# A change to a kernel

A Trainium2 kernel in raw Bass. Each change is traced through the code before it is run; then its result is given, and at the end why.

## The inputs

From the reference program:

~~~python
kernel_name = 'mk_recurrent_d1_jaxref_r8_f075e5'
~~~

The reference program's inputs, by name, type and shape:

~~~text
L0_attn_x: float32 [2, 1024, 128]
L0_attn_W_in: float32 [384, 128]
L0_attn_conv_w: float32 [192, 4]
L0_attn_conv_b: float32 [192]
L0_attn_W_gates: float32 [384, 192]
L0_attn_b_gates: float32 [384]
L0_attn_forget_base: float32 [192]
L0_attn_W_out: float32 [128, 192]
L0_ffn_Wqkv: float32 [6, 128, 3072]
L0_ffn_q_scale: float32 [6, 64]
L0_ffn_k_scale: float32 [6, 64]
L0_ffn_Wo: float32 [6, 1024, 128]
L0_ffn_ln_g: float32 [6, 128]
L0_ffn_ln_b: float32 [6, 128]
L0_ffn_W1: float32 [6, 128, 682]
L0_ffn_b1: float32 [6, 682]
L0_ffn_W2: float32 [6, 341, 128]
L0_ffn_b2: float32 [6, 128]
~~~

## The kernel

This version passes the check below. Parts that the changes do not touch are left out, as marked.

~~~python
import math
from contextlib import ExitStack
import numpy as np
import concourse.bass as bass
from concourse import mybir
F32 = mybir.dt.float32
I32 = mybir.dt.int32
ALU = mybir.AluOpType
ACT = mybir.ActivationFunctionType
AX = mybir.AxisListType
P = 128
B, SEQ, DIM = 2, 1024, 128
TILES = SEQ // P
HIDDEN, CONV_K = 192, 4
HID_LO, HID_HI = P, HIDDEN - P
DEPTH, HEADS, DH, WINDOW = 6, 16, 64, 32
INNER = HEADS * DH
HP = HEADS // 2
FF = int(DIM * 4 * 2 / 3)
FF_CHUNKS = [(c, min(P, FF - c)) for c in range(0, FF, P)]
QK_SCALE = 8.0
MASKED = -1e30
# ... lines 23 to 30 stand in the diff
def valid(step):
    return not isinstance(step, int) or 0 <= step < STEPS
def qn_order(i):
    order = []
# ... lines 35 to 48 stand in the diff
    for b in range(B):
        if valid(i - 2):
            order += [("probs", b, f) for f in range(2)]
        if valid(i - 1):
            order += [("qk", b, f) for f in range(4)]
    return order
def pv_order(i):
    order = []
# ... lines 57 to 63 stand in the diff
    if isinstance(i, int):
        n = sum(len(order(k)) for k in range(i)) + order(i).index(what)
        return n % 2, n // 2 + 1
    full = order(LOOP)
    n = sum(len(order(k)) for k in range(LOOP)) + full.index(what)
    return n % 2, (i - LOOP) * (len(full) // 2) + (n // 2 + 1)
def exists(order, i, what):
    return not isinstance(i, int) or (i >= 0 and what in order(i))
def build(nc, a):
    with ExitStack() as ctx:
        def sb(name, shape, dt=F32):
            return ctx.enter_context(nc.sbuf_tensor(name, shape, dt))
        def sem(name):
            return ctx.enter_context(nc.semaphore(name))
        x = sb("x", [P, B, 1 + SEQ])
        xmid = sb("xmid", [P, B, 1 + SEQ])
# ... lines 80 to 86 left out
def recurrent_branch(nc, a, x, branch, ident, eps_col, s_const):
    with ExitStack() as ctx:
        def sb(name, shape, dt=F32):
            return ctx.enter_context(nc.sbuf_tensor(name, shape, dt))
        def sem(name):
            return ctx.enter_context(nc.semaphore(name))
# ... lines 93 to 129 left out
        with nc.Block() as block:
# ... lines 131 to 239 left out
            def _(act):
# ... lines 241 to 257 left out
                for g in range(3):
                    s.activation(sig_in[:, g, :], ps[:, 2 * g:2 * g + 2, :].rearrange("p a b -> p (a b)"), ACT.Sigmoid,
                                 bias=par[:, g // 2, 6:7], scale=1.0).then_inc(s_i, 1)
# ... lines 261 to 272 left out
            def _(pe):
# ... lines 274 to 289 left out
                def from_y(c0):
                    for half in range(2):
                        cols = slice(half * COLS, (half + 1) * COLS)
# ... lines 293 to 309 left out
                for b in range(B):
                    hi = slice(HID_HI * b, HID_HI * (b + 1))
                    for half in range(2):
                        cols = slice(half * COLS, (half + 1) * COLS)
# ... lines 314 to 316 left out
def layers(nc, a, x, xmid, ident):
    with ExitStack() as ctx:
        def sb(name, shape, dt=F32):
            return ctx.enter_context(nc.sbuf_tensor(name, shape, dt))
        def sem(name):
            return ctx.enter_context(nc.semaphore(name))
        def per_stream(name, shape):
            return [sb(f"{name}{b}", shape) for b in range(B)]
        wqkv = sb("wqkv", [P, 3 * INNER])
# ... lines 326 to 332 stand in the diff
        first = sb("first", [P, TILES, WINDOW])
        centre_w = sb("centre_w", [P, P])
        mean_col = sb("mean_col", [P, 1])
        ones = sb("ones", [P, P])
        tab = sb("tab", [P, 4, DH])
        xs = per_stream("xs", [P, P])
        qk = per_stream("qk", [P, 2 * INNER])
# ... lines 340 to 350 left out
        pbd = sb("pbd", [P, HP, 2, 2, 2, WINDOW])
        oT = sb("oT", [P, HP, 2, 2 * WINDOW])
        fx, fc, fsq, fxn, diag = (sb(n, [P, B, P]) for n in ("fx", "fc", "fsq", "fxn", "diag"))
        hid = sb("hid", [P, len(FF_CHUNKS), B, P])
        ps_qn = [ctx.enter_context(nc.psum_tensor(f"ps_qn{i}", [P, COLS], F32)) for i in range(2)]
        ps_tr = [ctx.enter_context(nc.psum_tensor(f"ps_tr{i}", [P, COLS], F32)) for i in range(2)]
        ps_s = ctx.enter_context(nc.psum_tensor("ps_s", [P, HP, 2, 2 * WINDOW], F32))
        ps_pv = [ctx.enter_context(nc.psum_tensor(f"ps_pv{i}", [P, COLS], F32)) for i in range(2)]
        DOWN = slice(P, P + B * P)
# ... lines 360 to 366 stand in the diff
        def streams(name):
            return [sem(f"{name}{b}") for b in range(B)]
        tab_ready = sem("tab_ready")
        xs_ready, ss_sum, ss_ready, newton = map(streams, ("xs_ready", "ss_sum", "ss_ready", "newton"))
        rotated, added, qk_ready = map(streams, ("rotated", "added", "qk_ready"))
        v_carried, v_moved = map(streams, ("v_carried", "v_moved"))
        k_carried = streams("k_carried")
        s_full, s_read = sem("scores_filled"), sem("scores_read")
        max_ready, shifted, exp_ready, sum_ready, rec_ready, probs_ready = map(streams, (
            "max_ready", "shifted", "exp_ready", "sum_ready", "rec_ready", "probs_ready"))
        fx_ready, diag_ready, fxn_ready, gel_ready = map(sem, (
            "fx_ready", "diag_ready", "fxn_ready", "gelu_ready"))
        NEWTON = 11
        def layer_of(step):
            return step // TILES
        def cols(step, lead):
            return bass.ds((step % TILES) * P + lead, P)
        def at(step):
            return bass.ds(step % TILES, 1)
# ... lines 386 to 398 stand in the diff
                half(i, 1)
            with eng.Fori(LOOP, STEPS) as i:
                half(i, 0)
                half(i, 1)
            for i in range(STEPS, STEPS + DRAIN):
                half(i, 0)
                half(i, 1)
        with nc.Block() as block:
            @block.sync
            def _(sp):
                def load_wqkv(l, part):
                    c = slice(part * INNER, (part + 1) * INNER)
# ... lines 411 to 421 stand in the diff
                sp.dma_start(scales[:, :, :].rearrange("p l d -> p (l d)"), a["scales"].partition_broadcast(P)).then_inc(consts, 16)
# ... lines 423 to 429 stand in the diff
                        return
                    if isinstance(j, int) and j == 0:
                        sp.wait_ge(cleared, 1)
                    else:
                        wait_fill(sp, pv_full, pv_order, i, ("pv", b, 3))
                    sp.dma_start(v_back[b][0:WINDOW, :], v_own[b][P - WINDOW:P, :]).then_inc(v_carried[b], 16)
                    wait_fill(sp, qn_done, qn_order, j, ("qkv", b, 5))
                    sp.dma_start(v_back[b][WINDOW:P, :], v_new[b][0:P - WINDOW, :]).then_inc(v_moved[b], 16)
                    sp.wait_ge(v_carried[b], (j + 1) * 16)
                    sp.dma_start(v_own[b][:, :], v_new[b][:, :]).then_inc(v_moved[b], 16)
                def load_next_wqkv(l):
                    i = l * TILES + TILES - 1
                    wait_fill(sp, qn_full, qn_order, i, ("qkv", 1, 1))
                    load_wqkv(l + 1, 0)
                    move_v(i, 1)
                    wait_fill(sp, qn_full, qn_order, i, ("qkv", 1, 3))
                    load_wqkv(l + 1, 1)
                    wait_fill(sp, qn_full, qn_order, i, ("qkv", 1, 5))
# ... lines 448 to 478 stand in the diff
                def flat(t):
                    return t[:, :, :].rearrange("p b t -> p (b t)")
                def next_bank(i, what):
                    bank, n = fill(qn_order, i, what)
                    ring_free(pe, qn_done, bank, n)
                    return bank
                def qkv(i, b, chunks):
                    if not valid(i):
                        return
                    if 0 in chunks:
                        pe.wait_ge(xs_ready[b], i + 1)
                    pe.wait_ge(wqkv_in[chunks[0] // 2], (layer_of(i) + 1) * 16)
                    for c in chunks:
                        bank = next_bank(i, ("qkv", b, c))
                        mm(ps_qn[bank][:, :], xs[b][:, :], wqkv[:, c * COLS:(c + 1) * COLS],
                           start=True, stop=True).then_inc(qn_full[bank], 1)
                def transpose_probs(i, b):
                    j = i - 2
                    if not valid(j):
                        return
# ... lines 499 to 505 stand in the diff
                        last.then_inc(tr_full[bank], 1)
                def transpose_qk(i, b):
                    j = i - 1
                    if not valid(j):
                        return
                    for f in range(4):
# ... lines 512 to 518 stand in the diff
                        last.then_inc(tr_full[bank], 1)
                def scores(i, b):
                    j = i - 1
# ... lines 522 to 528 stand in the diff
                        wait_prev(pe, s_read, 2 * j, j)
                    for hp in range(HP):
                        for u in range(2):
                            for odd in range(2):
                                w = 2 * u + odd
                                last = mm(ps_s[64 * odd:64 * odd + 64, hp, u, :],
                                          qbd[:, hp, w, :, :].rearrange("p h q -> p (h q)"),
                                          kT[b][:, hp, WINDOW * w:WINDOW * (w + 2)], start=True, stop=True)
                    last.then_inc(s_full, 1)
                def probs_v(i, b):
                    j = i - 2
                    if not valid(j):
                        return
                    pe.wait_ge(v_moved[b], (j + 1) * 32)
# ... lines 543 to 549 stand in the diff
                            hp, odd = 2 * f + m // 2, m % 2
                            v = (v_own if odd else v_back)[b]
# ... lines 552 to 561 stand in the diff
                        pe.wait_ge(wo_in, (layer_of(j) + 1) * 16)
                        for f in (2, 3):
                            wait_fill(pe, pv_done, pv_order, i, ("pv", b, f))
# ... lines 565 to 583 stand in the diff
                        return
                    pe.wait_ge(fx_ready, n + 1)
                    bank = next_bank(i, "centre")
                    mm(ps_qn[bank][:, 0:B * P], centre_w[:, :], flat(fx), start=True, stop=True).then_inc(qn_full[bank], 1)
                def ffn_up(i, c):
                    m = i - 4
# ... lines 590 to 596 stand in the diff
                    mm(ps_qn[bank][0:w, 0:B * P], w1[:, r:r + w], flat(fxn), start=True, stop=True)
                    mm(ps_qn[bank][0:w, B * P:2 * B * P], w1[:, FF + r:FF + r + w], flat(fxn),
                       start=True, stop=True).then_inc(qn_full[bank], 1)
# ... lines 600 to 617 stand in the diff
            @block.scalar
            def _(act):
# ... lines 620 to 622 left out
                def evac_probs(i, b):
                    j = i - 2
                    if not valid(j):
                        return
                    pi, pb = before(i, b)
                    wait_fill(act, pv_full, pv_order, pi, ("pv", pb, 3))
# ... lines 629 to 639 stand in the diff
                    for c in chunks:
                        bank, n = fill(qn_order, i, ("qkv", b, c))
                        act.wait_ge(qn_full[bank], n)
                        if c < 4:
                            if c == 0:
                                wait_prev(act, added[b], i * 2, i)
                            f(qk[b][:, c * COLS:(c + 1) * COLS], ps_qn[bank][:, :], ACT.Copy)
                            if c == 0:
                                wait_prev(act, ss_sum[b], i, i)
                            f(sq[b][:, c * COLS:(c + 1) * COLS], ps_qn[bank][:, :], ACT.Square).then_inc(qn_done[bank], 1)
# ... lines 650 to 653 left out
                def evac_pv(i, b):
# ... lines 655 to 659 left out
                    for k in range(4):
                        bank, n = fill(pv_order, i, ("pv", b, k))
                        act.wait_ge(pv_full[bank], n)
                        for h in range(2):
                            rows = slice(DH * h, DH * (h + 1))
                            last = f(oT[rows, 2 * k:2 * k + 2, :, :].rearrange("p m a c -> p (m a) c"),
                                     ps_pv[bank][rows, :].rearrange("p (x h c) -> p x h c", h=2, c=DH)[:, :, h, :], ACT.Copy)
                        last.then_inc(pv_done[bank], 1)
                def evac_qk(i, b):
# ... lines 669 to 675 left out
                    for k in range(2):
                        bank, n = fill(tr_order, i, ("qk", b, k))
                        act.wait_ge(tr_full[bank], n)
                        for h in range(2):
# ... lines 680 to 692 stand in the diff
                    act.wait_ge(shifted[b], j + 1)
                    f(pr[b][:, :, :, :], pr[b][:, :, :, :], ACT.Exp, scale=QK_SCALE).then_inc(exp_ready[b], 1)
                def ffn_square(i):
# ... lines 696 to 698 left out
                    bank, k = fill(qn_order, i, "centre")
                    act.wait_ge(qn_full[bank], k)
                    if not (isinstance(n, int) and n == 0):
                        wait_fill(act, pv_done, pv_order, i - 1, ("out", 1))
                    f(fc[:, :, :].rearrange("p b t -> p (b t)"), ps_qn[bank][:, 0:B * P], ACT.Copy)
                    if not (isinstance(n, int) and n == 0):
                        wait_fill(act, pv_full, pv_order, i - 1, ("out", 0))
                    f(fsq[:, :, :].rearrange("p b t -> p (b t)"), ps_qn[bank][:, 0:B * P], ACT.Square).then_inc(qn_done[bank], 1)
                def ffn_gelu(i, c):
                    m = i - 4
                    if not valid(m):
                        return
# ... lines 711 to 736 stand in the diff
            def _(dve):
                v = nc.vector
                def shift_in(i, b):
                    if not valid(i):
                        return
                    if not (isinstance(i, int) and i == 0):
                        wait_fill(dve, qn_full, qn_order, i - 1, ("qkv", b, 5))
                    v.tensor_copy(xs[b][0:64, :], x[0:64, b, cols(i, 1)])
                    v.tensor_copy(xs[b][64:P, :], x[64:P, b, cols(i, 0)]).then_inc(xs_ready[b], 1)
# ... lines 746 to 759 left out
                def sine(s, b, k):
                    if not valid(s):
                        return
                    if b:
                        dve.wait_ge(added[0], 2 * s + k + 1)
                    elif not (isinstance(s, int) and s == 0):
                        dve.wait_ge(added[1], 2 * (s - 1) + k + 1)
                    dve.wait_ge(tab_ready, s + 1)
                    part = slice(k * INNER, (k + 1) * INNER)
                    swapped = qk[b][:, part].rearrange("p (h s d) -> p h s d", s=2, d=DH // 2)[:, :, ::-1, :]
                    v.tensor_tensor(t2[:, part].rearrange("p (h s d) -> p h s d", s=2, d=DH // 2), swapped,
                                    tab[:, 2 * k + 1:2 * k + 2, :].rearrange("p o (s d) -> p o s d", s=2)
                                    .broadcast_to([P, HEADS, 2, DH // 2]), ALU.mult).then_inc(rotated[b], 1)
                def cosine(s, b, k):
                    if not valid(s):
                        return
                    dve.wait_ge(rotated[b], 4 * s + 2 * k + 1)
                    src = qk[b][:, k * INNER:(k + 1) * INNER].rearrange("p (h d) -> p h d", d=DH)
                    v.tensor_tensor(src, src, tab[:, 2 * k:2 * k + 1, :].broadcast_to([P, HEADS, DH]),
                                    ALU.mult).then_inc(rotated[b], 1)
# ... lines 780 to 811 left out
                def masked(j, b):
# ... lines 813 to 816 left out
                    flat = pr[b][:, :, :, :].rearrange("p m u k -> p m (u k)")
                    v.tensor_tensor(flat, ps_s[:, :, :, :].rearrange("p m u k -> p m (u k)"),
                                    mask[:, at(j), :].broadcast_to([P, HP, P]), ALU.add).then_inc(s_read, 1)
                def maxima(j, b):
                    if not valid(j):
                        return
                    dve.wait_ge(s_read, 2 * j + b + 1)
                    v.tensor_reduce(rmax[b][:, :], pr[b][:, :, :, :].rearrange("p m u k -> p (m u) k"), AX.X,
                                    ALU.max).then_inc(max_ready[b], 1)
                def less_max(j, b):
                    if not valid(j):
                        return
                    dve.wait_ge(max_ready[b], j + 1)
                    rows = pr[b][:, :, :, :].rearrange("p m u k -> p (m u) k")
                    v.tensor_tensor(rows, rows, rmax[b][:, :].unsqueeze(2).broadcast_to([P, 2 * HP, 2 * WINDOW]),
                                    ALU.subtract).then_inc(shifted[b], 1)
                def row_sums(j, b):
                    if not valid(j):
                        return
                    dve.wait_ge(exp_ready[b], j + 1)
                    v.tensor_reduce(rsum[b][:, :], pr[b][:, :, :, :].rearrange("p m u k -> p (m u) k"), AX.X,
                                    ALU.add).then_inc(sum_ready[b], 1)
                def row_recips(j, b):
                    if not valid(j):
                        return
# ... lines 842 to 847 stand in the diff
                                           x[:, b, cols(j, 1)].rearrange("p (u a q) -> p a u q", u=2, a=2), ALU.add)
# ... lines 849 to 855 stand in the diff
                        if not (isinstance(n, int) and n == 0):
                            dve.wait_ge(newton[0], NEWTON * i)
                        last = v.tensor_scalar(ss[0][:, 2 * HEADS:], ps_pv[bank][:, VAR:VAR + B], LN_EPS, None, ALU.add)
# ... lines 859 to 867 stand in the diff
                        return
                    j, m = i - 3, i - 4
                    bank, k = fill(pv_order, i - 1, ("out", 1))
                    dve.wait_ge(pv_full[bank], k)
                    if valid(j):
                        last = residual(bank, j, 1)
                    if valid(m):
                        wait_fill(dve, qn_full, qn_order, i - 1, ("up", 2))
                        last = v.tensor_tensor(fxn[:, :, :].rearrange("p b t -> p (b t)"),
                                               fc[:, :, :].rearrange("p b t -> p (b t)"), ps_pv[bank][:, DOWN], ALU.mult)
# ... lines 878 to 885 stand in the diff
                    if not valid(n):
                        return
                    for b in range(B):
                        wait_fill(dve, pv_done, pv_order, i - 1, ("out", b))
                    if not (isinstance(n, int) and n == 0):
                        wait_fill(dve, qn_full, qn_order, i - 1, "centre")
                    v.tensor_copy(fx[0:64, :, :], xmid[0:64, :, cols(n, 1)])
                    v.tensor_copy(fx[64:P, :, :], xmid[64:P, :, cols(n, 0)]).then_inc(fx_ready, 1)
                def ffn_diag(i):
# ... lines 895 to 898 left out
                    if not (isinstance(n, int) and n == 0):
                        wait_fill(dve, pv_full, pv_order, i - 1, ("out", 1))
                    for s in range(B):
                        last = v.tensor_scalar(diag[:, s, :], ident[:, :], rinv[0][:, 2 * HEADS + s:2 * HEADS + s + 1], None,
                                               ALU.mult)
                    last.then_inc(diag_ready, 1)
                def ffn_gate(i, c):
                    m = i - 4
                    if not valid(m):
                        return
                    w = FF_CHUNKS[c][1]
# ... lines 910 to 916 stand in the diff
                        for k in ks:
# ... lines 918 to 978 stand in the diff
                    else:
# ... lines 980 to 996 left out
            def _(pool):
# ... lines 998 to 1005 left out
                def add(s, b, k):
                    if not valid(s):
                        return
                    wait_fill(pool, tr_full, tr_order, s, ("qk", b, 2))
                    wait_fill(pool, tr_full, tr_order, s, ("qk", b, 3))
                    pool.wait_ge(rotated[b], 4 * s + 2 * k + 2)
                    part = slice(k * INNER, (k + 1) * INNER)
                    g.tensor_tensor(qkr[b][:, part], qk[b][:, part], t2[:, part], ALU.add).then_inc(added[b], 1)
                def scale(s, b, k):
# ... lines 1015 to 1022 left out
                def scale_probs(j, b):
# ... lines 1024 to 1026 left out
                    rows = pr[b][:, :, :, :].rearrange("p m u k -> p (m u) k")
                    g.tensor_tensor(rows, rows, rrec[b][:, :].unsqueeze(2).broadcast_to([P, 2 * HP, 2 * WINDOW]),
                                    ALU.mult).then_inc(probs_ready[b], 1)
                def half(i, b):
                    s, j, other = (i, i - 1, 0) if b else (i - 1, i - 2, 1)
# ... lines 1032 to 1039 stand in the diff
                steps(pool, half)
def combine(nc, a, x, branch, ident):
    with ExitStack() as ctx:
        def sem(name):
            return ctx.enter_context(nc.semaphore(name))
        NT = B * TILES
# ... lines 1046 to 1049 left out
        xin_in, sig_ready, silu_ready, prod_ready, tr_full, sum_ready, out_sent = map(sem, (
# ... lines 1051 to 1085 left out
def rotary_constants():
# ... lines 1087 to 1093 left out
    scale = np.power(base[None, :], power[:, None]).astype(f)
# ... lines 1095 to 1125 left out
    small = np.zeros((DEPTH, P, SMALL), np.float32)
    small[:, :, SM_G], small[:, :, SM_B], small[:, :, SM_B2] = np.asarray(L0_ffn_ln_g), np.asarray(L0_ffn_ln_b), np.asarray(L0_ffn_b2)
    b1 = np.asarray(L0_ffn_b1)
# ... lines 1129 to 1145 left out
~~~

## The check

Each version is built for the chip and then run in the instruction-level simulator with its race detector on. The run must end, and the outputs must be finite and agree with the reference within bounds. A version can fail by a data race, a semaphore race, a deadlock, NaN or inf, wrong values, a read of memory that it has not written, or a refusal by the build. The simulator fills memory that was never written with NaN and refuses most reads of bytes that still belong to an earlier tile.

## Change 1, to the kernel above

~~~diff
--- before.py
+++ after.py
@@ -23,8 +23,8 @@
 LN_EPS = 1e-5
 NORM_FLOOR_SQ = 1e-24
 STEPS = DEPTH * TILES
-LOOP = 5
-DRAIN = 4
+LOOP = 6
+DRAIN = 5
 COLS = 512
 SM_G, SM_B, SM_B2, SM_VAL, SM_GATE = 0, 1, 2, 3, 6
 SMALL = 9
@@ -35,14 +35,16 @@
     for b in range(B):
         if valid(i):
             order += [("qkv", b, 0), ("qkv", b, 1)]
-        if b == 0 and valid(i - 4):
-            order += [("up", 0), ("up", 1)]
         if b == 0 and valid(i - 3):
             order += ["centre"]
-        if b == 0 and valid(i - 4):
+        if valid(i):
+            order += [("qkv", b, 2), ("qkv", b, 3)]
+        if b == 1 and valid(i - 4):
+            order += [("up", 0), ("up", 1)]
+        if valid(i):
+            order += [("qkv", b, 4), ("qkv", b, 5)]
+        if b == 1 and valid(i - 4):
             order += [("up", 2)]
-        if valid(i):
-            order += [("qkv", b, c) for c in range(2, 6)]
     return order
 def tr_order(i):
     order = []
@@ -57,7 +59,7 @@
     for b in range(B):
         if valid(i - 2):
             order += [("pv", b, f) for f in range(4)]
-        if valid(i - 2) or valid(i - 3) or (b == 0 and valid(i - 4)):
+        if valid(i - 2) or valid(i - 3) or (b == 0 and valid(i - 5)):
             order += [("out", b)]
     return order
 def fill(order, i, what):
@@ -326,7 +328,9 @@
         wo = sb("wo", [P, HP, DIM])
         w1 = sb("w1", [P, 2 * FF])
         w2 = sb("w2", [P, len(FF_CHUNKS), DIM])
-        small = sb("small", [P, SMALL])
+        ln_gb = sb("ln_gb", [P, SM_B2])
+        b2 = sb("b2", [P, 2])
+        b1 = sb("b1", [P, SMALL - SM_VAL])
         rot = sb("rot", [P, TILES, 4 * DH])
         scales = sb("scales", [P, DEPTH, 4 * DH])
         mask = sb("mask", [P, TILES, P])
@@ -360,7 +364,7 @@
         VAR = P + B * P
         consts, cleared, centre_ready = sem("consts_loaded"), sem("cleared"), sem("centre_w_ready")
         wqkv_in = [sem(f"w{n}_loaded") for n in "qkv"]
-        wo_in, ffn_in = sem("wo_loaded"), sem("ffn_loaded")
+        wo_in, gb_in, w1_in, w2_in, b2_in = map(sem, ("wo_loaded", "ln_gb_loaded", "w1_loaded", "w2_loaded", "b2_loaded"))
         qn_full, qn_done = [[sem(f"qn_{n}{i}") for i in range(2)] for n in ("filled", "evacuated")]
         tr_full, tr_done = [[sem(f"tr_{n}{i}") for i in range(2)] for n in ("filled", "evacuated")]
         pv_full, pv_done = [[sem(f"pv_{n}{i}") for i in range(2)] for n in ("filled", "evacuated")]
@@ -386,13 +390,13 @@
         def wait_prev(eng, semaphore, value, step):
             if not (isinstance(step, int) and step == 0):
                 eng.wait_ge(semaphore, value)
-        def wait_fill(eng, sems, order, i, what):
+        def wait_fill(eng, sems, order, i, what, per=1):
             if exists(order, i, what):
                 bank, n = fill(order, i, what)
-                eng.wait_ge(sems[bank], n)
-        def ring_free(eng, done, bank, count):
+                eng.wait_ge(sems[bank], n * per)
+        def ring_free(eng, done, bank, count, per=1):
             if not (isinstance(count, int) and count == 1):
-                eng.wait_ge(done[bank], count - 1)
+                eng.wait_ge(done[bank], (count - 1) * per)
         def steps(eng, half):
             for i in range(LOOP):
                 half(i, 0)
@@ -411,11 +415,17 @@
                     sp.dma_start(wqkv[:, c], a["Wqkv"][l, :, c]).then_inc(wqkv_in[part], 16)
                 def load_wo(l):
                     sp.dma_start(wo[:, :, :], a["Wo"][l, :, :].rearrange("(c p) n -> p c n", p=P)).then_inc(wo_in, 16)
-                def load_ffn(l):
-                    sp.dma_start(w1[:, :], a["W1"][l, :, :]).then_inc(ffn_in, 16)
-                    sp.dma_start(w2[:, 0:2, :], a["W2"][l, 0:2 * P, :].rearrange("(c p) n -> p c n", p=P)).then_inc(ffn_in, 16)
-                    sp.dma_start(w2[0:FF - 2 * P, 2, :], a["W2"][l, 2 * P:FF, :]).then_inc(ffn_in, 16)
-                    sp.dma_start(small[:, :], a["small"][l, :, :]).then_inc(ffn_in, 16)
+                def load_gb(l):
+                    sp.dma_start(ln_gb[:, :], a["small"][l, :, 0:SM_B2]).then_inc(gb_in, 16)
+                def load_w1(l):
+                    sp.dma_start(w1[:, :], a["W1"][l, :, :]).then_inc(w1_in, 16)
+                def load_b1(l):
+                    sp.dma_start(b1[:, :], a["small"][l, :, SM_VAL:SMALL]).then_inc(w1_in, 16)
+                def load_w2(l):
+                    sp.dma_start(w2[:, 0:2, :], a["W2"][l, 0:2 * P, :].rearrange("(c p) n -> p c n", p=P)).then_inc(w2_in, 16)
+                    sp.dma_start(w2[0:FF - 2 * P, 2, :], a["W2"][l, 2 * P:FF, :]).then_inc(w2_in, 16)
+                def load_b2(l):
+                    sp.dma_start(b2[:, :], a["small"][l, :, SM_B2:SM_B2 + 2]).then_inc(b2_in, 16)
                 for part in range(3):
                     load_wqkv(0, part)
                 sp.dma_start(rot[:, :, :], a["rot"]).then_inc(consts, 16)
@@ -423,7 +433,11 @@
                 sp.dma_start(mask[:, :, :], a["mask"]).then_inc(consts, 16)
                 sp.dma_start(first[:, :, :], a["first"]).then_inc(consts, 16)
                 load_wo(0)
-                load_ffn(0)
+                load_gb(0)
+                load_w1(0)
+                load_b1(0)
+                load_w2(0)
+                load_b2(0)
                 def move_v(i, b):
                     j = i - 1
                     if not valid(j):
@@ -448,31 +462,46 @@
                     load_wqkv(l + 1, 2)
                 for l in range(DEPTH + 1):
                     i = l * TILES
+                    again = 0 < l < DEPTH
                     for b in range(B):
                         move_v(i, b)
                     for b in range(B):
                         move_v(i + 1, b)
-                    if 0 < l < DEPTH:
+                    if again:
                         wait_fill(sp, pv_full, pv_order, i + 1, ("out", 1))
                         load_wo(l)
-                    if l < DEPTH:
-                        for b in range(B):
-                            move_v(i + 2, b)
-                        move_v(i + 3, 0)
-                        if l > 0:
-                            wait_fill(sp, pv_done, pv_order, i + 3, ("out", 0))
-                            load_ffn(l)
-                        move_v(i + 3, 1)
-                        for b in range(B):
-                            move_v(i + 4, b)
+                    for b in range(B):
+                        move_v(i + 2, b)
+                    if again:
+                        sp.wait_ge(fxn_ready, i)
+                        load_gb(l)
+                    for b in range(B):
+                        move_v(i + 3, b)
+                    if again:
+                        wait_fill(sp, qn_full, qn_order, i + 3, ("up", 2))
+                        load_w1(l)
+                        wait_fill(sp, qn_done, qn_order, i + 3, ("up", 2))
+                        load_b1(l)
+                    move_v(i + 4, 0)
+                    if again:
+                        wait_fill(sp, pv_full, pv_order, i + 4, ("out", 0))
+                        load_w2(l)
+                        wait_fill(sp, pv_done, pv_order, i + 4, ("out", 0))
+                        load_b2(l)
+                    move_v(i + 4, 1)
+                    if l == 0:
+                        for t in range(5, TILES - 1):
+                            for b in range(B):
+                                move_v(t, b)
+                    elif l < DEPTH:
                         with sp.Fori(5, TILES - 1) as t:
                             for b in range(B):
                                 move_v(i + t, b)
-                        move_v(i + TILES - 1, 0)
-                        if l < DEPTH - 1:
-                            load_next_wqkv(l)
-                        else:
-                            move_v(i + TILES - 1, 1)
+                    move_v(i + TILES - 1, 0)
+                    if l < DEPTH - 1:
+                        load_next_wqkv(l)
+                    else:
+                        move_v(i + TILES - 1, 1)
             @block.tensor
             def _(pe):
                 mm, tr = nc.tensor.matmul, nc.tensor.transpose
@@ -499,7 +528,7 @@
                     pe.wait_ge(probs_ready[b], j + 1)
                     for f in range(2):
                         bank, n = fill(tr_order, i, ("probs", b, f))
-                        ring_free(pe, tr_done, bank, n)
+                        ring_free(pe, tr_done, bank, n, 2)
                         for m in range(4):
                             last = tr(ps_tr[bank][:, m * P:(m + 1) * P],
                                       pr[b][:, 4 * f + m, :, :].rearrange("p u k -> p (u k)"), ident[:, :])
@@ -512,7 +541,7 @@
                         if f % 2 == 0:
                             pe.wait_ge(qk_ready[b], 2 * j + f // 2 + 1)
                         bank, n = fill(tr_order, i, ("qk", b, f))
-                        ring_free(pe, tr_done, bank, n)
+                        ring_free(pe, tr_done, bank, n, 2)
                         for m in range(4):
                             last = tr(ps_tr[bank][:, m * P:(m + 1) * P], qkr[b][:, (4 * f + m) * P:(4 * f + m + 1) * P],
                                       ident[:, :])
@@ -522,7 +551,7 @@
                     if not valid(j):
                         return
                     for f in (2, 3):
-                        wait_fill(pe, tr_done, tr_order, i, ("qk", b, f))
+                        wait_fill(pe, tr_done, tr_order, i, ("qk", b, f), 2)
                     if b:
                         pe.wait_ge(s_read, 2 * j + 1)
                     else:
@@ -543,7 +572,7 @@
                     pe.wait_ge(v_carried[b], (j + 1) * 16)
                     for f in range(4):
                         if f % 2 == 0:
-                            wait_fill(pe, tr_done, tr_order, i, ("probs", b, f // 2))
+                            wait_fill(pe, tr_done, tr_order, i, ("probs", b, f // 2), 2)
                         bank, n = fill(pv_order, i, ("pv", b, f))
                         ring_free(pe, pv_done, bank, n)
                         for m in range(4):
@@ -552,10 +581,10 @@
                             last = mm(ps_pv[bank][:, m * P:(m + 1) * P], v[:, hp * P:(hp + 1) * P],
                                       pbd[:, hp, odd, :, :, :].rearrange("p h u q -> p (h u q)"), start=True, stop=True)
                         last.then_inc(pv_full[bank], 1)
-                def out_fill(i, b):
+                def out_projection(i, b):
                     if not exists(pv_order, i, ("out", b)):
                         return
-                    j, n, m = i - 2, i - 3, i - 4
+                    j, n, m = i - 2, i - 3, i - 5
                     bank, k = fill(pv_order, i, ("out", b))
                     ring_free(pe, pv_done, bank, k)
                     if valid(j):
@@ -565,19 +594,25 @@
                         for hp in range(HP):
                             last = mm(ps_pv[bank][:, 0:P], wo[:, hp, :], oT[:, hp, :, :].rearrange("p a c -> p (a c)"),
                                       start=(hp == 0), stop=(hp == HP - 1))
+                    if b == 0 and valid(m):
+                        pe.wait_ge(w2_in, (layer_of(m) + 1) * 32)
+                        wait_fill(pe, qn_done, qn_order, i - 1, ("up", 2))
+                        for c, (r, w) in enumerate(FF_CHUNKS):
+                            last = mm(ps_pv[bank][:, DOWN], w2[0:w, c, :], hid[0:w, c, :, :].rearrange("p b t -> p (b t)"),
+                                      start=(c == 0), stop=(c == len(FF_CHUNKS) - 1))
                     if b == 0 and valid(n):
                         wait_fill(pe, qn_done, qn_order, i, "centre")
                         for s in range(B):
                             last = mm(ps_pv[bank][:, VAR + s:VAR + s + 1], fsq[:, s, :], mean_col[:, :], start=True, stop=True)
-                    if b == 0 and valid(m):
-                        wait_fill(pe, qn_done, qn_order, i, ("up", 2))
-                        for c, (r, w) in enumerate(FF_CHUNKS):
-                            last = mm(ps_pv[bank][:, DOWN], w2[0:w, c, :], hid[0:w, c, :, :].rearrange("p b t -> p (b t)"),
-                                      start=(c == 0), stop=(c == len(FF_CHUNKS) - 1))
-                    if b == 1 and valid(n):
-                        pe.wait_ge(diag_ready, n + 1)
-                        last = mm(ps_pv[bank][:, DOWN], ones[:, :], flat(diag), start=True, stop=True)
-                    last.then_inc(pv_full[bank], 1)
+                    if b == 0 or not valid(n):
+                        last.then_inc(pv_full[bank], 1)
+                def ffn_broadcast(i):
+                    n = i - 3
+                    if not valid(n):
+                        return
+                    bank, k = fill(pv_order, i, ("out", 1))
+                    pe.wait_ge(diag_ready, n + 1)
+                    mm(ps_pv[bank][:, DOWN], ones[:, :], flat(diag), start=True, stop=True).then_inc(pv_full[bank], 1)
                 def ffn_centre(i):
                     n = i - 3
                     if not valid(n):
@@ -590,7 +625,7 @@
                     if not valid(m):
                         return
                     if c == 0:
-                        pe.wait_ge(ffn_in, (layer_of(m) + 1) * 64)
+                        pe.wait_ge(w1_in, (layer_of(m) + 1) * 32)
                         pe.wait_ge(fxn_ready, m + 1)
                     r, w = FF_CHUNKS[c]
                     bank = next_bank(i, ("up", c))
@@ -600,18 +635,20 @@
                 def half(i, b):
                     transpose_probs(i, b)
                     qkv(i, b, (0, 1))
-                    if b == 0:
-                        ffn_up(i, 0)
                     probs_v(i, b)
                     if b == 0:
+                        ffn_centre(i)
+                    qkv(i, b, (2, 3))
+                    transpose_qk(i, b)
+                    if b == 1:
+                        ffn_up(i, 0)
                         ffn_up(i, 1)
-                        ffn_centre(i)
-                        ffn_up(i, 2)
-                    transpose_qk(i, b)
-                    qkv(i, b, (2, 3))
+                    out_projection(i, b)
                     scores(i, b)
                     qkv(i, b, (4, 5))
-                    out_fill(i, b)
+                    if b == 1:
+                        ffn_up(i, 2)
+                        ffn_broadcast(i)
                 pe.wait_ge(cleared, 1)
                 pe.wait_ge(centre_ready, 1)
                 steps(pe, half)
@@ -629,11 +666,8 @@
                     for k in range(2):
                         bank, n = fill(tr_order, i, ("probs", b, k))
                         act.wait_ge(tr_full[bank], n)
-                        for u in range(2):
-                            rows = slice(DH * u, DH * (u + 1))
-                            last = f(pbd[rows, 4 * k:4 * k + 4, :, :, u, :].rearrange("p m a h q -> p (m a h) q"),
-                                     ps_tr[bank][rows, :].rearrange("p (x q) -> p x q", q=WINDOW), ACT.Copy)
-                        last.then_inc(tr_done[bank], 1)
+                        f(pbd[0:DH, 4 * k:4 * k + 4, :, :, 0, :].rearrange("p m a h q -> p (m a h) q"),
+                          ps_tr[bank][0:DH, :].rearrange("p (x q) -> p x q", q=WINDOW), ACT.Copy).then_inc(tr_done[bank], 1)
                 def evac_qkv(i, b, chunks):
                     if not valid(i):
                         return
@@ -680,13 +714,13 @@
                             rows = slice(DH * h, DH * (h + 1))
                             last = f(qbd[rows, 4 * k:4 * k + 4, :, h, :],
                                      ps_tr[bank][rows, :].rearrange("p (m w q) -> p m w q", m=4, w=4), ACT.Copy)
-                        last.then_inc(tr_done[bank], 1)
+                        last.then_inc(tr_done[bank], 2)
                     act.wait_ge(k_carried[b], j + 1)
                     for k in range(2):
                         bank, n = fill(tr_order, i, ("qk", b, 2 + k))
                         act.wait_ge(tr_full[bank], n)
                         f(kT[b][:, 4 * k:4 * k + 4, WINDOW:],
-                          ps_tr[bank][:, :].rearrange("p (m t) -> p m t", m=4), ACT.Copy).then_inc(tr_done[bank], 1)
+                          ps_tr[bank][:, :].rearrange("p (m t) -> p m t", m=4), ACT.Copy).then_inc(tr_done[bank], 2)
                 def exps(j, b):
                     if not valid(j):
                         return
@@ -711,26 +745,28 @@
                     bank, k = fill(qn_order, i, ("up", c))
                     act.wait_ge(qn_full[bank], k)
                     if c == 0 and not (isinstance(m, int) and m == 0):
-                        wait_fill(act, pv_full, pv_order, i - 1, ("out", 0))
+                        wait_fill(act, pv_full, pv_order, i, ("out", 0))
                     w = FF_CHUNKS[c][1]
                     f(hid[0:w, c, :, :].rearrange("p b t -> p (b t)"), ps_qn[bank][0:w, B * P:2 * B * P], ACT.Gelu,
-                      bias=small[0:w, SM_GATE + c:SM_GATE + c + 1], scale=1.0).then_inc(gel_ready, 1)
+                      bias=b1[0:w, len(FF_CHUNKS) + c:len(FF_CHUNKS) + c + 1], scale=1.0).then_inc(gel_ready, 1)
                 def half(i, b):
                     evac_probs(i, b)
                     evac_qkv(i, b, (0, 1))
-                    if b == 0:
-                        ffn_gelu(i, 0)
                     evac_pv(i, b)
                     if b == 0:
-                        ffn_gelu(i, 1)
                         ffn_square(i)
-                        ffn_gelu(i, 2)
+                    evac_qkv(i, b, (2, 3))
+                    if b == 0:
                         exps(i - 2, 1)
                     else:
                         exps(i - 1, 0)
                     evac_qk(i, b)
-                    evac_qkv(i, b, (2, 3))
+                    if b == 1:
+                        ffn_gelu(i, 0)
+                        ffn_gelu(i, 1)
                     evac_qkv(i, b, (4, 5))
+                    if b == 1:
+                        ffn_gelu(i, 2)
                 act.wait_ge(cleared, 1)
                 steps(act, half)
             @block.vector
@@ -842,6 +878,16 @@
                     dve.wait_ge(sum_ready[b], j + 1)
                     wait_prev(dve, probs_ready[b], j, j)
                     v.reciprocal(rrec[b][:, :], rsum[b][:, :]).then_inc(rec_ready[b], 1)
+                def evac_probs(i, b):
+                    j = i - 2
+                    if not valid(j):
+                        return
+                    wait_fill(dve, pv_full, pv_order, *((i, ("pv", 0, 3)) if b else (i - 1, ("pv", 1, 3))))
+                    for k in range(2):
+                        bank, n = fill(tr_order, i, ("probs", b, k))
+                        dve.wait_ge(tr_full[bank], n)
+                        v.tensor_copy(pbd[DH:P, 4 * k:4 * k + 4, :, :, 1, :].rearrange("p m a h q -> p (m a h) q"),
+                                      ps_tr[bank][DH:P, :].rearrange("p (x q) -> p x q", q=WINDOW)).then_inc(tr_done[bank], 1)
                 def residual(bank, j, b):
                     return v.tensor_tensor(xmid[:, b, cols(j, 1)].rearrange("p (u a q) -> p a u q", u=2, a=2),
                                            ps_pv[bank][:, 0:P].rearrange("p (a u q) -> p a u q", u=2, a=2),
@@ -849,7 +895,7 @@
                 def take_out0(i):
                     if not exists(pv_order, i, ("out", 0)):
                         return
-                    j, n, m = i - 2, i - 3, i - 4
+                    j, n, m = i - 2, i - 3, i - 5
                     bank, k = fill(pv_order, i, ("out", 0))
                     dve.wait_ge(pv_full[bank], k)
                     if valid(n):
@@ -859,9 +905,10 @@
                     if valid(j):
                         last = residual(bank, j, 0)
                     if valid(m):
+                        dve.wait_ge(b2_in, (layer_of(m) + 1) * 16)
                         last = v.scalar_tensor_tensor(x[:, :, cols(m, 1)],
                                                       ps_pv[bank][:, DOWN].rearrange("p (b t) -> p b t", b=B),
-                                                      small[:, SM_B2:SM_B2 + 1], xmid[:, :, cols(m, 1)], ALU.add, ALU.add)
+                                                      b2[:, 0:1], xmid[:, :, cols(m, 1)], ALU.add, ALU.add)
                     last.then_inc(pv_done[bank], 1)
                 def take_out1(i):
                     if not exists(pv_order, i - 1, ("out", 1)):
@@ -878,8 +925,8 @@
                     last.then_inc(pv_done[bank], 1)
                     if valid(m):
                         dve.wait_ge(pv_done[bank], k)
-                        dve.wait_ge(ffn_in, (layer_of(m) + 1) * 64)
-                        v.tensor_scalar(fxn[:, :, :], fxn[:, :, :], small[:, SM_G:SM_G + 1], small[:, SM_B:SM_B + 1],
+                        dve.wait_ge(gb_in, (layer_of(m) + 1) * 16)
+                        v.tensor_scalar(fxn[:, :, :], fxn[:, :, :], ln_gb[:, SM_G:SM_G + 1], ln_gb[:, SM_B:SM_B + 1],
                                         ALU.mult, ALU.add).then_inc(fxn_ready, 1)
                 def ffn_shift(i):
                     n = i - 3
@@ -910,7 +957,7 @@
                     bank, k = fill(qn_order, i, ("up", c))
                     dve.wait_ge(gel_ready, 3 * m + c + 1)
                     gel = hid[0:w, c, :, :].rearrange("p b t -> p (b t)")
-                    v.scalar_tensor_tensor(gel, ps_qn[bank][0:w, 0:B * P], small[0:w, SM_VAL + c:SM_VAL + c + 1], gel,
+                    v.scalar_tensor_tensor(gel, ps_qn[bank][0:w, 0:B * P], b1[0:w, c:c + 1], gel,
                                            ALU.add, ALU.mult).then_inc(qn_done[bank], 1)
                 def half0(i):
                     def root(*ks):
@@ -918,61 +965,55 @@
                             inverse_root(i - 1, 1, None, k)
                     s, j = i - 1, i - 2
                     take_out1(i)
+                    evac_probs(i, 0)
                     carry_k(i, 0)
                     masked(j, 1)
                     ffn_shift(i)
+                    sine(s, 1, 0)
                     maxima(j, 1)
+                    cosine(s, 1, 0)
+                    less_max(j, 1)
                     square_sums(s, 1)
-                    less_max(j, 1)
+                    sine(s, 1, 1)
                     floor(s, 1)
-                    ffn_gate(i, 0)
+                    cosine(s, 1, 1)
                     root(0)
-                    sine(s, 1, 0)
+                    row_sums(j, 1)
                     root(1)
-                    cosine(s, 1, 0)
+                    row_recips(j, 1)
                     root(2)
-                    ffn_gate(i, 1)
-                    root(3)
-                    ffn_gate(i, 2)
-                    root(4)
-                    row_sums(j, 1)
-                    root(5)
-                    row_recips(j, 1)
-                    root(6)
-                    sine(s, 1, 1)
-                    root(7)
-                    cosine(s, 1, 1)
-                    root(8)
                     shift_in(i, 1)
-                    root(9, 10)
+                    root(*range(3, NEWTON))
                 def half1(i):
                     def root(*ks):
                         for k in ks:
                             inverse_root(i, 0, i - 3, k)
                     s, j = i, i - 1
                     take_out0(i)
+                    evac_probs(i, 1)
                     carry_k(i, 1)
                     masked(j, 0)
+                    sine(s, 0, 0)
+                    maxima(j, 0)
+                    cosine(s, 0, 0)
+                    less_max(j, 0)
                     square_sums(s, 0)
-                    maxima(j, 0)
+                    sine(s, 0, 1)
                     floor(s, 0)
-                    less_max(j, 0)
+                    cosine(s, 0, 1)
                     root(0)
-                    sine(s, 0, 0)
+                    row_sums(j, 0)
                     root(1)
-                    cosine(s, 0, 0)
+                    row_recips(j, 0)
                     root(2)
-                    row_sums(j, 0)
+                    shift_in(i + 1, 0)
                     root(3)
-                    row_recips(j, 0)
+                    ffn_gate(i, 0)
                     root(4)
-                    sine(s, 0, 1)
-                    root(5)
-                    cosine(s, 0, 1)
-                    root(6, 7)
-                    shift_in(i + 1, 0)
-                    root(8, 9, 10)
+                    ffn_gate(i, 1)
+                    root(*range(5, NEWTON))
                     ffn_diag(i)
+                    ffn_gate(i, 2)
                 def half(i, b):
                     if b:
                         half1(i)
@@ -1032,8 +1073,8 @@
                     if b:
                         tables(i)
                     add(s, other, 0)
+                    add(s, other, 1)
                     scale_probs(j, other)
-                    add(s, other, 1)
                     scale(s, other, 0)
                     scale(s, other, 1)
                 pool.wait_ge(consts, 64)
~~~

### Trace

1. Hunks in order.
   - LOOP becomes 6 and DRAIN 5.
   - `qn_order`: centre sits after q(0,1); "up" moves to the b=1 half.
   - `pv_order`: out 0 takes `i - 5`.
   - `small` is split into `ln_gb`, `b2` and `b1`; `ffn_in` is split into `gb_in`, `w1_in`, `w2_in` and `b2_in`.
   - `wait_fill` and `ring_free` gain `per`.
   - The sync queue gets new loaders and a new weight schedule.
   - PE: `tr_done` waits are doubled, `out_fill` is split into `out_projection` and `ffn_broadcast`, and `half` is reordered.
   - ACT: evacuates only rows 0:64 of probs, adds 2 to `tr_done` for qk, moves the gelus, and takes its bias from `b1`.
   - DVE: new `evac_probs` on rows 64:128, `b2`/`ln_gb`/`b1` operands, and both halves reordered, with `sine` and `cosine` moved ahead of `square_sums`.
   - Pool: both `add` calls precede `scale_probs`.

2. Ring counts. A full `qn_order` step is q00, q01, centre, q02, q03, q04, q05, q10, q11, q12, q13, up0, up1, q14, q15, up2: 16 fills, even. PE issues in that order in both halves, and ACT reads the fills in that order. A symbolic `i - 1` at i=6 refers to step 5. Step 5 is full, because `valid(i - 5)` holds there with value 0, so LOOP=6 is right. Drain steps 48 to 52 give m = 43..47, so the last tile is finished.

3. Does `out_projection` use an undefined `last`? At i=50, b=1, j=48 is invalid and n=47 is valid, so `if b == 0 or not valid(n)` is false and `ffn_broadcast` increments instead. At i=52, b=0, m=47 sets `last`. The DOWN group finishes before VAR's `start=True` in the same bank, so the clearing of has_written bits that the Trainium skill's PSUM page describes cuts no open group.

4. `tr_done` now counts 2 per fill. Probs get 1 from ACT and 1 from DVE; qk gets 2 from ACT. `ring_free(..., 2)` waits for 2*(count-1) before fill `count` exists, so only the older fills can supply that sum. ACT reads partitions 0-63 and DVE 64-127 of one bank at once; those are different quadrants, which the same page says may run together. The DVE write to `pbd` is guarded by `pv_full` of the preceding ("pv", ., 3). Any use of `tr_done` inside lines left out, such as `carry_k`, cannot be checked.

5. Weight reloads, l=1, i=8.
   - `fxn_ready >= 8` means m=7 has finished, at step 11, before `load_gb`.
   - up2 of step 11 filled frees `w1`; the same fill evacuated frees `b1`.
   - out 0 of step 12 (m=7) filled frees `w2`; evacuated, it frees `b2`.
   - The users wait for `w1_in` 64, `w2_in` 64, `b2_in` 32 and `gb_in` 32.
   - None of these events needs a `move_v` queued behind the wait: `fxn_ready >= 8` needs only `move_v(10)`, up2 of step 11 needs `move_v(11)`, and both are issued before their waits; take_out0(12) needs no `move_v(12, 1)`. No cycle appears.
   - Slices: `b1` holds columns 3..8, so gate bias c is at 3+c, with three chunks (128, 128, 85). This agrees.

6. `hid` reuse: gelu 0 at step i waits for out 0 of step i, which reads tile m-1. PE issues that in half 0, before up0. The W2 matmul waits for up2 evacuated at i-1. q14 needs gate 0 and q15 needs gate 1, and both gates are queued on DVE before `ffn_diag`; PE reaches `ffn_broadcast` after up2. This closes without a deadlock.

7. DVE reorder. Formerly `square_sums(s, b)` came before `sine(s, b, 0)`; now `half1` runs `take_out0`, `evac_probs`, `carry_k`, `masked`, then `sine(s, 0, 0)`. The question is what orders `sine`'s read of `qk[b]` after ACT's `f(qk[b][:, c * COLS:(c + 1) * COLS], ps_qn[bank][:, :], ACT.Copy)`. `sine` is printed whole: it waits on `added` of the other stream and on `tab_ready`, never on `qn_done`.

8. Middle trip, i=10, b=0: `take_out0` waits for `pv_full` of out 0. PE reached that after centre (which waited for q00's evacuation) and q02 (which waited for q01's). Chunks 0 and 1 are therefore in `qk[0]`, and the read is ordered. For b=1 in half0, `take_out1` waits for out 1 of i-1, issued after up2, so all of q10..q13 are evacuated. Steady state holds.

9. First trip, i=0, half1. `take_out0(0)` returns because out 0 is not in order(0). `evac_probs(0, 1)` has j=-2, and `masked(-1, 0)` is invalid. `sine(0, 0, 0)`: b is 0 and s is the integer 0, so neither `added` branch waits. Only `tab_ready >= 1` remains. That comes from Pool's `tables(0)`, whose inputs are constants; its body is left out, but the table is not computed from `qk`. The DVE calls before it at step 0 are shifts from `x`, with no printed wait on ACT. So the read of `qk[0][:, 0:1024]` has no printed ordering against ACT's writes of chunks 0 and 1.

10. Is there a second instance? At i=1, half0, `take_out1(1)` finds no out 1 in step 0 and `masked(-1, 1)` is invalid. `sine(0, 1, 0)` waits for `added[0] >= 1`, which stems from stream 0's rotation. The preceding `shift_in(1, 0)` waits only for q05 filled, before q10 in PE order. Thus `qk[1]` is also unordered by the printed lines. At i=1, half1, `masked(0, 0)` waits for scores(1, 0), issued after q02 and q03, which waited for q00 and q01; that trip closes.

11. Does the k-part suffer? `sine(s, b, 1)` still follows `square_sums`, whose waits lie in left-out lines; its order relative to that call is kept. Pool's swap is harmless: `add(s, b, 1)` needs `rotated` 4s+4, which DVE produces before `row_recips`.

12. Weighing. Ring counts, reload waits and the split evacuation hold. The fault is in the prologue, where moving `sine` ahead of `square_sums` drops the only apparent wait on ACT's `qk` copy. In time, `wqkv` part q is loaded before the constants behind `tab_ready`, so ACT will probably have written by then. The expected result is therefore an unordered read and write reported by the race detector, rather than NaN from unwritten bytes. The forecast is a data race on `qk[0]` at step 0.

Verdict before the run: it fails with a data race (chance of passing: 12 in 100).

### Result

The version read memory that it had not written, or went out of bounds.

~~~text
RuntimeError: Attempt to read data for sbuf tensor qk0 (id: 57) accessed memory that's potentially conflicting with
  - alpha (line 92, 
~~~

## Trying a fix

Step 9 found it; step 10 found its twin on `qk[1]`. The message, cut after "line 92", names `qk0`, id 57; line 92 belongs to `alpha`. The stale-byte refusal came instead of a race report. `sine` must itself wait for both chunks it reads.

~~~diff
--- before.py
+++ after.py
@@ -797,4 +797,5 @@
                     if not valid(s):
                         return
+                    wait_fill(dve, qn_done, qn_order, s, ("qkv", b, 2 * k + 1))
                     if b:
                         dve.wait_ge(added[0], 2 * s + k + 1)
~~~

ACT evacuates chunk 2k before chunk 2k+1, so the new wait covers both halves `sine` reads, for either stream. Chunks 1 and 3 need only DVE calls queued earlier, so no cycle appears. At i=6, s=5 is a full step, so the symbolic count agrees. Later fills of a bank are ordered after the counted evacuation. The remaining risk is a second fault in left-out lines, such as `carry_k`, that the early refusal hid. Chance of passing: 83 in 100.

The patched version passed the check.

The pass bears out that `sine` lacked a wait on ACT. It does not show the wait for `qk[1]`, or that for k=1, to be needed on its own. The patch cures the missing order. No reordered call is moved back, though `sine` can no longer run ahead of ACT's copies. The patched version was not run on a chip.

## Why change 1 failed

A reader on one engine needs a wait, its own or that of a call ahead of it on the same engine, that stands after the writer's work on another; the Trainium skill's architecture page calls unsynchronised concurrent access a real hazard. Before the change `sine` followed `square_sums`, whose left-out body likely carried that wait. `qn_done` rises on the `Square` that ACT issues after the `Copy`. Counted in the changed version, line 92 is the `return` of the `sb` helper in `recurrent_branch`, so the message names `alpha` as a tensor of that function. The refusal of another tensor's bytes is the checker's rule; what a chip would return was not run.

The trace in hindsight. Steps 7, 9 and 10 reached the cause; step 12 chose the wrong symptom. It wrote "ACT will probably have written by then", because the q part of `wqkv` is issued before the constants. Issue order of DMAs is not completion order. The load is also only one link: PE further waits for `cleared`, `centre_ready` and `xs_ready[0]`, then the matmul and ACT's copy must run, while `sine` itself needs only `tab_ready`. No printed line shows that longer chain ending first.

Step 9 also placed the read on the first trip, where `qk[0]` has no earlier write. An unordered first read can meet bytes never written under that name, which the stated check refuses, so a read of unwritten memory deserved at least equal weight with a data race.

Step 2 gives the wrong reason for step 5 being full: `qn_order` names no `i - 5`, and it is full from step 4 on, where `valid(i - 4)` first holds. The count of 16 fills in step 2 and the orders in steps 6 and 8 hold.

To carry over. When a reorder moves a reader ahead of calls that may have carried its wait, list the waits of the reader and of the calls still ahead of it on its engine, trip by trip from the first, where the step-0 guards skip some. If what is left unordered is the first write of that buffer, forecast an unwritten read as readily as a race.
